# A change to a kernel

A Trainium2 kernel in raw Bass. Each change is traced through the code before it is run; then its result is given, and at the end why.

## The inputs

The reference program's inputs, by name, type and shape:

~~~text
L0_attn_x: float32 [2, 2048, 256]
L0_attn_Wq: float32 [256, 2048]
L0_attn_Wk: float32 [256, 2048]
L0_attn_Wv: float32 [256, 2048]
L0_attn_Wo: float32 [2048, 256]
L0_attn_betas: float32 [1, 16, 1, 128]
L0_ffn_gate_w: float32 [32, 256]
L0_ffn_gate_bias: float32 [32]
L0_ffn_w1: float32 [32, 256, 128]
L0_ffn_w2: float32 [32, 128, 256]
L0_ffn_w3: float32 [32, 256, 128]
L0_ffn_shared_gate: float32 [256, 256]
L0_ffn_shared_up: float32 [256, 256]
L0_ffn_shared_down: float32 [256, 256]
~~~

## The kernel

This version passes the check below. Parts that the changes do not touch are left out, as marked.

~~~python
import math
import concourse.bass as bass
from concourse import mybir
from contextlib import ExitStack
fp32 = mybir.dt.float32
fp32r = mybir.dt.float32r
u32 = mybir.dt.uint32
i32 = mybir.dt.int32
ALU = mybir.AluOpType
ACT = mybir.ActivationFunctionType
AX = mybir.AxisListType
B, S, D = 2, 2048, 256
H, DK = 16, 128
SEG = 64
BLK = 2 * SEG
NBLK = S // BLK
NC = D // 128
HG = 4
NG = H // HG
T = HG * B
ZC = DK + 1
E, F, FS = 32, 128, 256
GR, GE = 4, 8
TOPK = 4
N = B * S
PIECES = H
QR = SEG // PIECES
CAP = 2 * (256 * TOPK // E)
ROW = D + E
# ... lines 30 to 42 left out
def link_on(eng, sem, base, noted=None):
    count = [0]
    def link(ins, alone=False):
# ... lines 46 to 51 left out
def layer(nc, ctx, io, scratch, out):
    def sb(name, shape, dt=fp32):
        return ctx.enter_context(nc.sbuf_tensor(name, shape, dt))
    def sem(name):
        return ctx.enter_context(nc.semaphore(name))
# ... lines 57 to 59 left out
    TG = 2
    NTG = NBLK // TG
    FRONT = 4
    PART = (NBLK - 3) * BLK // 2
    RB = 8
    MB = 4
    FC = FS // 128
    QUARTERS = N // QUART
    YB = 4
    NK = NBLK // YB
    NT = NBLK * NG
# ... lines 71 to 75 left out
    WR, WC = 4, 2
    GO, PLACE = [0, 1, 3, 2], [0, 1, 2, 1]
# ... lines 78 to 84 stand in the diff
            size = math.prod(shape[1:])
# ... lines 86 to 95 left out
        w_hi, w_lo = (first.enter_context(nc.sbuf_tensor(name, [128, NG, 3, NC, HG * DK], fp32r))
                      for name in ("w_hi", "w_lo"))
    shared_place = sb("shared_place", [128, 2 * NG * 3 * NC * HG * DK])
    with ExitStack() as first:
        xt_hi, xt_lo = (first.enter_context(nc.sbuf_tensor(name, [128, NC, 2, BLK], fp32r))
                        for name in ("xt_hi", "xt_lo"))
        step_place = first.enter_context(nc.sbuf_tensor("step_place", [128, STEP_PLACE], fp32))
        att_hi, att_lo = (first.enter_context(
            nc.sbuf_tensor(name, [128, PIECES, 3, B * 2 * MR], fp32r)) for name in ("att_hi", "att_lo"))
        wo = first.enter_context(nc.sbuf_tensor("wo", [128, WR, 2, D], fp32r))
        behind = first.enter_context(nc.sbuf_tensor("behind", [128, CAP + 1 + NP], fp32))
    expert_place = sb("expert_place", [128, 2 * NC * 2 * BLK + STEP_PLACE + 6 * PIECES * B * MR * 2
                                       + 2 * WR * D + CAP + 1 + NP])
# ... lines 109 to 114 stand in the diff
    sil = take([128, FC, TG * B * BLK])
    sh = take([128, FC, TG * B * BLK])
    xt = take([128, 5 * TG, NC, B, BLK])
    acc = take([128, NBLK, B, D])
# ... lines 119 to 127 left out
    first_kept = shared_place[:, NG * 3 * NC * HG * DK + PART:NG * 3 * NC * HG * DK + PART + CAP]
    flat_toks = toks[:, :, :].rearrange("p e c -> p (e c)")
    at = 2 * CAP + 2 * BLK
    mid, mid_kept = flat_toks[0:B * E, 0:at], flat_toks[0:B * E, at:at + CAP]
# ... lines 132 to 140 left out
    w2 = we[:, :, EB * NC * 2 * F:EB * (NC * 2 * F + D)].rearrange("p i (e d) -> p i e d", e=EB)
# ... lines 142 to 148 stand in the diff
    pickv = rows_place[0:B * E, at:at + BLK]
# ... lines 150 to 167 left out
    am = [take([128, 2, HG, DK]), take([128, 1, HG, DK])]
# ... lines 169 to 174 stand in the diff
    x_cols = turned[:, :]
    x1t = turned[:, :].rearrange("p (c b t) -> p c b t", c=NC, b=B)
# ... lines 177 to 179 left out
    at = 2 * NC * 2 * BLK + STEP_PLACE
# ... lines 181 to 184 left out
    wo_fourth = expert_place[:, at:at + WR * D]
# ... lines 186 to 192 stand in the diff
    zero = sb("zero", [128, ZEROS])
# ... lines 194 to 207 left out
    wsum = sb("wsum", [128, 3, B])
    desc = sb("desc", [B * E, BLK])
# ... lines 210 to 213 left out
    yt = expert_place[:, 0:NBLK * B * D].rearrange("p (n b d) -> p n b d", n=NBLK, b=B)
    def bank(name):
        return ctx.enter_context(nc.psum_tensor(name, [128, 512], fp32))
    bank_p = [bank("bank_p0"), bank("bank_p1")]
    bank_a, bank_v = bank("bank_a"), bank("bank_v")
# ... lines 219 to 225 left out
    names = ("w_hi_done w_lo_done bt_arrived bt_exp bt_ready bt_stored "
             "rows_arrived ident_ready "
             "gw_arrived gwt_mm gwt_ready const_ready zero_ready zeroed desc_ready "
             "x_arrived xres_arrived x_normed xt_mm xt_hi_ready xt_lo_ready "
# ... lines 230 to 241 stand in the diff
             "wc_ready y_added out_stored").split()
# ... lines 243 to 251 stand in the diff
    FIRST = [[1, 2, 0]] + [[1, 0, 2]] * (NG - 1)
# ... lines 253 to 260 left out
    GATE_STEPS, PICK_STEP, STATS_STEPS, NEWTONS = 20, 15, 5, 3
    LN_STEPS = STATS_STEPS + 3 * NEWTONS
# ... lines 263 to 279 stand in the diff
        return [t[:, :, PLACE[n % NG], :].rearrange("p a (b s m) -> p b s a m", b=B, s=2)[:, :, seg, :, :]
# ... lines 281 to 283 left out
    def _(sp):
        def load_w(g):
            for m in FIRST[g]:
                if g:
                    sp.wait_ge(w_arrived[m], 16 * g)
                w = io[("Wq", "Wk", "Wv")[m]].rearrange("(c p) n -> p c n", p=128)
                sp.dma_start(w_land[:, g, m, :, :], w[:, :, GO[g] * HG * DK:(GO[g] + 1) * HG * DK]
                             ).then_inc(w_arrived[m], 16)
        def load_betas(n):
            if n:
                sp.wait_ge(s["vb_ready"], 2 * n)
            g = n % NG
# ... lines 296 to 320 stand in the diff
            for q in range(4):
                b, part = divmod(q, 2)
                at = b * S + part * PART
                sp.dma_start(first_picks[q * E:(q + 1) * E, :], scratch["picks"][:, at:at + PART]
                             ).then_inc(s["picks_arrived"], 16)
        def body(blk, first, last):
# ... lines 327 to 329 left out
# ... lines 330 to 342 stand in the diff
# ... lines 343 to 363 left out
# ... lines 364 to 369 stand in the diff
# ... lines 370 to 383 left out
        def load_res(half):
# ... lines 385 to 391 stand in the diff
            for b, g, seg, p in parts():
# ... lines 393 to 409 stand in the diff
            sp.wait_ge(s["pickv_ready"], blk + 1)
            for b in range(B):
                at = b * S + (blk - 1) * BLK
# ... lines 413 to 419 left out
        def load_batch(i):
            e = slice(i * EB, (i + 1) * EB)
            for which, n in enumerate(("w1", "w3")):
                sp.dma_start(w13[:, i, :, :, which, :].rearrange("p e c f -> p (e c) f"),
                             io[n][e].rearrange("e (c p) f -> p (e c) f", p=128)
                             ).then_inc(we_arrived[i], 16)
            sp.dma_start(w2[:, i, :, :], io["w2"][e].rearrange("e p d -> p e d")
                         ).then_inc(we_arrived[i], 16)
# ... lines 428 to 434 stand in the diff
                sp.dma_start(t[:, :, :], io[n].rearrange("(c p) f -> p c f", p=128)
                             ).then_inc(s2["shared_arrived"], 16)
            load_columns(0)
            load_columns(1)
        def more_columns():
            sp.wait_ge(s["v_mm"], 2 * (NT - NG + 3))
            load_columns(2)
# ... lines 442 to 487 stand in the diff
# ... lines 488 to 500 left out
        for half in range(2):
            rows = ROWS[half]
            nc.gpsimd.affine_select(out=mask[rows, :], in_=mask[rows, :], compare_op=ALU.is_ge,
                                    fill=MASKED, base=0, pattern=[[-1, SEG]],
# ... lines 505 to 512 stand in the diff
# ... lines 513 to 525 left out
        nc.gpsimd.iota(junk[:, :], pattern=[[0, NB], [128, 2]], base=N, channel_multiplier=1,
                       allow_small_or_imprecise_dtypes=True).then_inc(s2["id_ready"], 1)
        nc.gpsimd.memset(first_half[:, :], 0.0).then_inc(s2["id_ready"], 1)
        pool.wait_ge(s2["id_ready"], 2)
        nc.gpsimd.memset(first_half[HALF[0], :], 1.0).then_inc(s2["id_ready"], 1)
        nc.gpsimd.iota(spare[:, :], pattern=[[1, CAP]], base=0, channel_multiplier=0,
# ... lines 532 to 547 stand in the diff
                hi, lo, copy = att_parts(n, seg)
                nc.gpsimd.tensor_tensor(lo, copy, hi.bitcast(fp32), ALU.subtract
                                        ).then_inc(s["att_split"], 1)
        def load_wo(k):
# ... lines 552 to 561 stand in the diff
                n = blk * NG + g
                nxt = not (last and g == NG - 1)
                pool.wait_ge(s["s_max"], n + 1)
                nc.gpsimd.tensor_tensor(sm[:, :, :], sm[:, :, :],
                                        smx[:, :].unsqueeze(2).to_broadcast([128, T, SEG]),
                                        ALU.subtract).then_inc(s["s_shifted"], 1)
                if n >= 2:
# ... lines 569 to 581 stand in the diff
                    for seg in range(2):
                        values_kept(n + 1, seg)
                    for seg in range(2):
# ... lines 585 to 599 stand in the diff
# ... lines 600 to 634 left out
    def _(act):
# ... lines 636 to 682 left out
        def read_out(n, seg):
# ... lines 684 to 693 left out
            ins.then_inc(s["am_ready"], 1)
        def attended(n):
            blk, g = divmod(n, NG)
            half = 2 * blk - (2, 1, 1, 0)[g]
# ... lines 698 to 704 stand in the diff
                got = seg_bank[seg][:, :].rearrange("p (b a m) -> p b a m", b=B, a=PIECES)
# ... lines 706 to 717 stand in the diff
# ... lines 718 to 724 left out
        nc.scalar.activation(gwt[:, :, :], bank_s[:, 0:NC * E], ACT.Copy
# ... lines 726 to 731 stand in the diff
        for i in range(1, 3):
# ... lines 733 to 739 stand in the diff
                n = blk * NG + g
                nxt = not (last and g == NG - 1)
# ... lines 742 to 754 left out
# ... lines 755 to 763 stand in the diff
                if g == 3 and not first:
# ... lines 765 to 783 left out
        def logits_exp(blk):
            act.wait_ge(s["lg_mm"], blk)
            nc.scalar.activation(eg[:, :, :], bank_a[:, 0:B * E], ACT.Exp, scale=-1.0
                                 ).then_inc(s["lg_exp"], 1)
        def side_x1t(blk):
            act.wait_ge(s["x1t_mm"], blk)
            act.wait_ge(s["xt_lo_ready"], min(blk + 2, NBLK))
            if blk > NBLK - 2:
                act.wait_ge(s["x1t_stored"], 16 * (blk - 1))
                act.wait_ge(s["lg_mm"], blk - 1)
            nc.scalar.activation(turned[:, :], bank_a[:, :], ACT.Copy).then_inc(s["x1t_ready"], 1)
        def shared_silu(g, fc):
            act.wait_ge(s2["g_mm"], FC * g + fc + 1)
            if g:
                act.wait_ge(s2["sh_ready"], FC * (g - 1) + fc + 1)
            nc.scalar.activation(sil[:, fc, :], bank_g[fc][:, :], ACT.Silu
# ... lines 800 to 815 stand in the diff
# ... lines 816 to 847 left out
# ... lines 848 to 854 stand in the diff
# ... lines 855 to 914 left out
        def delta(n, seg, more=True):
# ... lines 916 to 956 left out
        def out_add(k, bank=bank_v):
# ... lines 958 to 964 left out
            nc.vector.tensor_tensor(rows, rows, bank[:, 0:D], ALU.add).then_inc(s["out_added"], 1)
        def x1_rows(blk):
            return [x_half[(2 * (blk - 1) + f) % 3] for f in range(2)]
        def x1_stats(blk):
            dve.wait_ge(s["out_added"], 2 * QS * blk if blk < NBLK else SLOTS - QS + 1)
            norm_stats(ln_x1, x1_rows(blk), "ln2_step", (blk - 1) * LN_STEPS)
        def x1_newton(blk, first_round, rounds):
# ... lines 972 to 980 stand in the diff
            return link_on(dve, s["gate_step"], (blk - 1) * GATE_STEPS + before, s["dve_noted"])
# ... lines 982 to 1017 left out
        def gate_picks(blk):
# ... lines 1019 to 1023 left out
# ... lines 1024 to 1035 stand in the diff
            dve.wait_ge(s["pickt_mm"], blk)
            dve.wait_ge(s["desc_ready"], B + blk - 1)
            if NBLK - 2 <= blk < NBLK:
                at = 2 * CAP + (blk - NBLK + 2) * BLK
# ... lines 1040 to 1063 left out
        done_rounds = [0]
        def earliest(count):
            for _ in range(count):
                first_earliest(done_rounds[0])
                done_rounds[0] += 1
# ... lines 1069 to 1083 left out
        for seg in range(2):
# ... lines 1085 to 1095 left out
        def shared_mul(g, fc):
            dve.wait_ge(s2["sil_ready"], FC * g + fc + 1)
            dve.wait_ge(s2["u_mm"], FC * g + fc + 1)
            if g:
                dve.wait_ge(s2["d_mm"], TG * g)
            nc.vector.tensor_tensor(sh[:, fc, :], sil[:, fc, :], bank_u[fc][:, :], ALU.mult
                                    ).then_inc(s2["sh_ready"], 1)
# ... lines 1103 to 1105 left out
            nc.vector.tensor_tensor(a, a, bank_d[k][:, :], ALU.add).then_inc(s2["acc_ready"], 1)
        link = link_on(dve, s2["top_step"], 0)
        def top8(out, values, r):
            link(nc.vector.max(out[:, 8 * r:8 * r + 8], values))
            link(nc.vector.match_replace(out=values, in_to_replace=out[:, 8 * r:8 * r + 8],
                                         in_values=values, imm_value=-1.0))
        dve.wait_ge(s["const_ready"], 3)
        dve.wait_ge(s["bt_stored"], 32)
        def body(blk, first, last):
            for g in range(NG):
# ... lines 1116 to 1147 left out
                    x1_newton(blk, 2, 1)
# ... lines 1149 to 1155 stand in the diff
                state(n, g, 0)
# ... lines 1157 to 1189 left out
                    x1_newton(blk, 0, 1)
# ... lines 1191 to 1197 stand in the diff
                    state_last(n, g, 1)
                    state(n, g, 1)
        def gate(blk):
# ... lines 1201 to 1205 left out
            gate_picks(blk)
# ... lines 1207 to 1223 stand in the diff
        rows = x_half[(2 * NBLK - 1) % 3]
        nc.vector.tensor_tensor(rows, rows, bank_v[:, 0:D], ALU.add).then_inc(s["out_added"], 1)
        x1_stats(NBLK)
# ... lines 1227 to 1239 stand in the diff
                                        mid_kept[b * E:(b + 1) * E, :])
# ... lines 1241 to 1251 stand in the diff
                shared_mul(2, 0)
# ... lines 1253 to 1320 left out
        for i in range(NP + 3):
# ... lines 1322 to 1333 left out
            if i < NP:
                if i % 2 == 0:
                    same_tokens(i // 2)
# ... lines 1337 to 1344 stand in the diff
            nc.vector.tensor_tensor(a, a, y, ALU.add).then_inc(s2["y_added"], 1)
# ... lines 1346 to 1363 left out
    def _(pe):
        mm = nc.tensor.matmul
        def x_transposes(bank=bank_a):
# ... lines 1367 to 1461 left out
        def attended_transposes(n):
            for seg in range(2):
                pe.wait_ge(s["att_summed"], 2 * n + seg + 1)
                if seg and n >= 2:
                    pe.wait_ge(s["out_added"], 2 * n - 2)
                out = seg_bank[seg][:, :].rearrange("p (b a j q) -> p b a j q", b=B, j=HG, q=QR)
                t = am[0][:, n % 2] if seg == 0 else am[1][:, 0]
                for j in range(HG):
                    ins = nc.tensor.transpose(out[:, :, :, j, :], t[:, j, :], by_piece[seg][:, :])
                ins.then_inc(s["att_mm"], 1)
        def probability_transposes(n):
            pe.wait_ge(s["p_ready"], n + 1)
            for j in range(HG):
                ins = nc.tensor.transpose(
                    bank_s[:, j * BLK:(j + 1) * BLK],
# ... lines 1477 to 1500 stand in the diff
            for b in range(B):
                for c in range(NC):
                    ins = mm(bank_a[:, b * E:(b + 1) * E], x1t[:, c, b, :], gwt[:, c, :],
                             start=c == 0, stop=c == NC - 1)
            ins.then_inc(s["lg_mm"], 1)
        def pick_transposes(blk):
            pe.wait_ge(s["gate_step"], GATE_STEPS * (blk - 1) + PICK_STEP)
            nc.tensor.transpose(bank_a[0:B * E, 0:BLK], pick[:, :, :].rearrange("p b e -> p (b e)"),
                                ident[:, :]).then_inc(s["pickt_mm"], 1)
# ... lines 1510 to 1527 left out
        for seg in range(2):
# ... lines 1529 to 1537 left out
        def shared_half(g, fc, which):
            w, bank_w, done = ((sg, bank_g, "g_mm"), (su, bank_u, "u_mm"))[which]
            if g:
                pe.wait_ge(s2["sil_ready"] if which == 0 else s2["sh_ready"], FC * (g - 1) + fc + 1)
            x = xt[:, TG * XSLOT[g]:TG * XSLOT[g] + TG]
            for c in range(NC):
                ins = mm(bank_w[fc][:, :], w[:, c, fc * 128:(fc + 1) * 128],
                         x[:, :, c, :, :].rearrange("p n b t -> p n (b t)"),
                         start=c == 0, stop=c == NC - 1)
# ... lines 1547 to 1553 stand in the diff
            pe.wait_ge(s2["sh_ready"], FC * g + FC)
            for k in range(TG):
                if g:
                    pe.wait_ge(s2["acc_ready"], TG * (g - 1) + k + 1)
                for b in range(B):
                    for fc in range(FC):
                        col = (k * B + b) * BLK
                        ins = mm(bank_d[k][:, b * D:(b + 1) * D], sh[:, fc, col:col + BLK],
                                 sd[:, fc, :], start=fc == 0, stop=fc == FC - 1)
                ins.then_inc(s2["d_mm"], 1)
# ... lines 1564 to 1616 left out
        def body(blk, first, last):
            for g in range(NG):
# ... lines 1619 to 1622 left out
                if nxt:
# ... lines 1624 to 1627 left out
                    for h in range(2):
                        pe.wait_ge(s["ksig_ready"], 2 * n + h + 1)
                        project_t(h, gn, 1).then_inc(s["k_mm"], 1)
                        if h == 0 and n >= 3:
                            pe.wait_ge(s["att_summed"], 2 * n)
                            project_out(2 * n - 5)
                else:
# ... lines 1635 to 1642 stand in the diff
# ... lines 1643 to 1689 left out
# ... lines 1690 to 1720 stand in the diff
# ... lines 1721 to 1746 left out
def build(nc, args, out):
    io = dict(zip(("x", "Wq", "Wk", "Wv", "Wo", "betas", "gate_w", "gate_bias", "w1", "w2", "w3",
                   "shared_gate", "shared_up", "shared_down"), args))
    scratch = {
        "x1": nc.dram_tensor("x1_rows", (NBLK, 128, B * D), fp32).ap(),
        "x1t": nc.dram_tensor("x1_normed_t", (NBLK, 128, NC * B * BLK), fp32).ap(),
        "rows": nc.dram_tensor("expert_rows", (N + CAP, ROW), fp32).ap(),
        "picks": nc.dram_tensor("picks", (E, N), fp32).ap(),
        "wo": nc.dram_tensor("wo_parts", (128, H, 2, D), fp32r).ap(),
# ... lines 1756 to 1787 left out
~~~

## The check

Each version is built for the chip and then run in the instruction-level simulator with its race detector on. The run must end, and the outputs must be finite and agree with the reference within bounds. A version can fail by a data race, a semaphore race, a deadlock, NaN or inf, wrong values, a read of memory that it has not written, or a refusal by the build. The simulator fills memory that was never written with NaN and refuses most reads of bytes that still belong to an earlier tile.

## Change 1, to the kernel above

~~~diff
--- before.py
+++ after.py
@@ -78,7 +78,6 @@
     MR = HG * QR
     QS = PIECES // WR
     SLOTS = 2 * NBLK * QS
-    MID_THEN = 3
     def carve(region):
         at = [0]
         def take(shape, dt=fp32):
@@ -109,6 +108,9 @@
     w_land = shared_place[:, NG * 3 * NC * HG * DK:].rearrange(
         "p (g m c n) -> p g m c n", g=NG, m=3, c=NC)
     take = carve(shared_place)
+    ACC_LAST = 2 * NC * FS + FC * D + 2 * FC * TG * B * BLK + 5 * TG * NC * B * BLK + (NBLK - YB) * B * D
+    MERGES = ACC_LAST + YB * B * D + E * CAP
+    ROWS_IN = MERGES + MB * 3 * 128 + 4 * D
     sg = take([128, NC, FS])
     su = take([128, NC, FS])
     sd = take([128, FC, D])
@@ -142,7 +144,8 @@
     take = carve(step_place)
     rows_place = sb("rows_place", [128, 3 * D + B * ROW + BLK + 3 * B * E])
     x_half = [rows_place[:, i * D:(i + 1) * D] for i in range(3)]
-    xrow = rows_place[:, 3 * D:3 * D + B * ROW].rearrange("p (b d) -> p b d", b=B)
+    xrow = rows_place[:, 3 * D:3 * D + 2 * D].rearrange("p (f d) -> p f d", f=2)
+    xw = rows_place[:, 5 * D:5 * D + B * E].rearrange("p (b e) -> p b e", b=B)
     gw, betas = rows_place[0:E, 0:D], rows_place[0:H, D:D + DK]
     bt = rows_place[0:H, D + DK:D + 2 * DK], rows_place[0:H, D + 2 * DK:D + 3 * DK]
     at = 3 * D + B * ROW
@@ -169,6 +172,7 @@
     rd = take([128, 2, 2 * HG])
     mask = take([128, SEG])
     ident = sb("ident", [128, 128])
+    by_half = ident[:, :].rearrange("p (g u i) -> p u g i", g=2, u=2 * B)
     by_piece = [take([128, 128]) for i in range(2)]
     turned = sb("turned", [128, NC * B * BLK])
     x_in = turned[:, :].rearrange("p (b d) -> p b d", b=B)
@@ -186,7 +190,15 @@
     wo_more = att_lo[:, :, :, :].rearrange("p a g m -> p (a g m)")
     wo_raw = [wo_land[:, i * WR * D:(i + 1) * WR * D] for i in range(3)] + [
         wo_fourth]
-    wo_parts = [wo[:, :, :, :], wo_more[:, WR * D:3 * WR * D].rearrange("p (i w d) -> p i w d", i=WR, w=2)]
+    def pieces(t):
+        return t.rearrange("p (i w d) -> p i w d", i=WR, w=2)
+    size = 2 * WR * D
+    wo_parts = [wo[:, :, :, :], pieces(wo_more[:, WR * D:3 * WR * D]),
+                pieces(att_hi[:, :, :, :].rearrange("p a g m -> p (a g m)")[:, 0:size]), wo[:, :, :, :]]
+    last_hi, last_lo = (t[:, :, :, :, :].rearrange("p g m c n -> p (g m c n)") for t in (w_hi, w_lo))
+    at = NG * 3 * NC * HG * DK
+    wo_last = [pieces(last_hi[:, at - size:at])] + [
+        pieces(last_lo[:, i - at:i - at + size]) for i in (ACC_LAST, MERGES, ROWS_IN)]
     ln_x, ln_x1 = [{part: sb(f"{part}_{of}", [128, B] + width) for part, width in
                     (("st", [6]), ("mv", [2]), ("v", []), ("rs", []), ("a", []), ("b", []))}
                    for of in ("x", "x1")]
@@ -230,12 +242,12 @@
              "q_mm k_mm v_mm s_mm kt_mm pt_mm numk_mm numq_mm upd_mm av_mm att_mm "
              "q_raw q_parts q_sig k_raw k_parts k_sig v_ready vb_ready vo_ready ksig_ready "
              "s_masked s_max s_shifted s_exp s_inv p_ready pt_ready "
-             "rdk_ready rdq_ready mem3_ready wo_used wo_moved wo_split att_split out_added x_turned dl_ready am_ready mem_ready att_summed att_ready "
+             "rdk_ready rdq_ready mem3_ready wo_used wo_moved wo_split weights_stored att_split out_added x_turned dl_ready am_ready mem_ready att_summed att_ready "
              "x1_normed x1_stored x1t_mm x1t_ready x1t_stored lg_mm lg_exp "
              "row_stored pickt_mm pickv_ready pickv_stored picks_arrived list_step lists_kept ln1_step ln2_step gate_step "
              "dve_noted").split()
     s = {n: sem(n) for n in names}
-    names2 = ("last_row_stored shared_arrived id_ready "
+    names2 = ("last_moved shared_arrived id_ready "
              "top_step sel_mm idx_ready toks_stored toks_arrived ident_kept merge_ready hits_ready "
              "target_step out_idx_ready g_mm u_mm sil_ready sh_ready d_mm acc_ready "
              "added t_mm rt_ready h_mm silu_ready hh_ready ht_mm ht_ready y_mm ys_ready m_mm yo_ready "
@@ -243,9 +255,10 @@
     s2 = {n: sem("p2_" + n) for n in names2}
     w_arrived = [sem(f"w_arrived{m}") for m in range(3)]
     wo_arrived = sem("wo_arrived")
+    wo_landed = [sem(f"wo_landed{c}") for c in range(2)]
     we_arrived = [sem(f"we_arrived{i}") for i in range(NB)]
     gathered = [sem(f"gathered{p}") for p in range(NP)]
-    xt_arrived = [sem(f"xt_arrived{g}") for g in range(NTG)]
+    xt_arrived = {g: sem(f"xt_arrived{g}") for g in (1, 2, 4, 5, 6, 7)}
     acc_arrived = [sem(f"acc_arrived{k}") for k in range(NK)]
     ROUNDS = CAP // 8
     ROWS = [slice(0, SEG), slice(SEG, BLK)]
@@ -263,17 +276,11 @@
     def blocks(eng, body):
         for blk in range(NBLK):
             body(blk, blk == 0, blk == NBLK - 1)
-    row_parts = scratch["rows"][0:N, :].rearrange("(b n s f g i) d -> b n g s i f d", b=B, s=2, f=2, g=2, i=MR)
+    row_parts = scratch["rows"][0:N, 0:D].rearrange("(b n s f g i) d -> b n g s i f d", b=B, s=2, f=2, g=2, i=MR)
     def parts():
         return [(b, g, seg, slice(((2 * g + b) * 2 + seg) * MR, ((2 * g + b) * 2 + seg + 1) * MR))
                 for b in range(B) for g in range(2) for seg in range(2)]
-    def store_last(eng, queue, b):
-        o = out.rearrange("b (n s f g i) d -> b n g s i f d", s=2, f=2, g=2, i=MR)
-        for k in range(NBLK - TG, NBLK):
-            eng.wait_ge(s2["acc_ready"], k + 1)
-            for b1, g, seg, p in parts():
-                if b1 == b:
-                    queue.dma_start(o[b, k, g, seg], acc[p, k, :, :]).then_inc(s2["out_stored"], 16)
+    weight_parts = scratch["rows"][0:N, D:ROW].rearrange("(b n p) e -> n p b e", b=B, p=BLK)
     def maps(t, n, h):
         return t[:, 0:2 + n % 2:1 + n % 2, HB * h:HB * h + HB, :, :].rearrange("p s j b t -> p s (j b t)")
     def att_parts(n, seg):
@@ -296,25 +303,31 @@
             sp.dma_start(beta_rows[:, :, :].rearrange("p j d -> p (j d)"),
                          scratch["betas"][HG * GO[g]:HG * GO[g] + HG, :].rearrange("h d -> (h d)").unsqueeze(0)
                          .to_broadcast([128, HG * DK])).then_inc(s["rows_arrived"], 16)
+        def land_wo(c):
+            sp.dma_start(wo_raw[c].rearrange("p (h n) -> p h n", h=WR),
+                         io["Wo"].rearrange("(h p) n -> p h n", p=128)[:, WR * c:WR * (c + 1), :]
+                         ).then_inc(wo_landed[c // 2], 16)
         def store_wo(c):
             sp.wait_ge(s["wo_split"], 2 * c + 2)
-            sp.dma_start(scratch["wo"][:, c * WR:(c + 1) * WR, :, :].bitcast(fp32), wo_parts[c % 2].bitcast(fp32)
+            sp.dma_start(scratch["wo"][:, c * WR:(c + 1) * WR, :, :].bitcast(fp32), wo_parts[c].bitcast(fp32)
                          ).then_inc(s["wo_moved"], 16)
         x_blocks = io["x"].rearrange("b (n p) d -> n p b d", p=BLK)
         sp.dma_start(x_in, x_blocks[0]).then_inc(s["x_arrived"], 16)
         load_w(0)
         sp.dma_start(gw, io["gate_w"]).then_inc(s["gw_arrived"], 16)
-        for c in range(QS):
-            sp.dma_start(wo_raw[c].rearrange("p (h n) -> p h n", h=WR),
-                         io["Wo"].rearrange("(h p) n -> p h n", p=128)[:, WR * c:WR * (c + 1), :]
-                         ).then_inc(s["wo_moved"], 16)
+        sp.wait_ge(s["gw_arrived"], 16)
+        land_wo(0)
+        land_wo(1)
+        load_w(1)
         sp.wait_ge(s["bt_ready"], 2)
         sp.dma_start(scratch["betas"], bt[1]).then_inc(s["bt_stored"], 16)
-        load_w(1)
+        land_wo(2)
+        land_wo(3)
         sp.wait_ge(s["bt_stored"], 16)
         load_betas(0)
         sp.dma_start(gbias[:, :, :], io["gate_bias"].unsqueeze(0).unsqueeze(0)
                      .to_broadcast([128, B, E])).then_inc(s["bt_stored"], 16)
+        store_wo(0)
         def load_picks():
             sp.wait_ge(s["pickv_stored"], 16 * B * (NBLK - 3))
             sp.wait_ge(s["v_mm"], 2 * (NT - NG + 1))
@@ -330,13 +343,12 @@
             load_betas(n + 1)
             if first:
                 load_x(1)
-                for g in range(2, NG):
-                    load_w(g)
-                store_wo(0)
+                load_w(2)
                 store_wo(1)
-                load_res(0)
+                load_w(3)
                 store_wo(2)
                 store_wo(3)
+                load_res(0)
                 zero_part(0)
                 spare = scratch["rows"][N:N + CAP, :].rearrange("n d -> (n d)").rearrange(
                     "(p k m) -> p k m", p=128, k=4)
@@ -364,6 +376,8 @@
             if not first:
                 store_columns(blk)
             load_res(2 * blk + 1)
+            if not first:
+                store_rows(blk)
         def load_x(blk):
             if blk == 1:
                 sp.wait_ge(s["xt_mm"], 1)
@@ -385,7 +399,7 @@
             blk, f = divmod(half, 2)
             if half >= 3:
                 sp.wait_ge(s["x1_normed"], (half - 3) // 2 + 1)
-                sp.wait_ge(s["x1_stored"], 32 * ((half - 3) // 2 + 1))
+                sp.wait_ge(s["x1_stored"], 256 * ((half - 3) // 2 + 1))
             else:
                 sp.wait_ge(s["gwt_mm"], 1)
             x = io["x"].rearrange("b (n s f g i) d -> b n f g s i d", n=NBLK, s=2, f=2, g=2)
@@ -393,17 +407,24 @@
                 sp.dma_start(x_half[half % 3][p, :], x[b, blk, f, g, seg]).then_inc(s["xres_arrived"], 16)
         def at(ap, blk):
             return ap[blk - 1:blk] if isinstance(blk, int) else ap[bass.ds(blk - 1, 1)]
+        def store_half(half):
+            blk, f = divmod(half, 2)
+            x1 = scratch["x1"].rearrange("n (s f g i) (b d) -> n f b g s i d", s=2, f=2, g=2, b=B)
+            for b, g, seg, p in parts():
+                sp.dma_start(x1[blk, f, b, g, seg], x_half[half % 3][p, :]).then_inc(s["x1_stored"], 16)
         def store_x1(blk):
-            sp.wait_ge(s["out_added"], 2 * QS * blk if blk < NBLK else SLOTS - QS + 1)
+            sp.wait_ge(s["out_added"], 2 * QS * blk)
             for f in range(2):
-                sp.dma_start(scratch["x1"][blk - 1][:, f * D:(f + 1) * D],
-                             x_half[(2 * (blk - 1) + f) % 3]).then_inc(s["x1_stored"], 16)
+                store_half(2 * (blk - 1) + f)
         def store_columns(blk):
             sp.wait_ge(s["x1t_ready"], blk)
             sp.dma_start(at(scratch["x1t"], blk).rearrange("n p d -> p (n d)"),
                          turned[:, :]).then_inc(s["x1t_stored"], 16)
         def store_routing(blk):
             sp.wait_ge(s["gate_step"], GATE_STEPS * blk)
+            sp.dma_start(weight_parts[blk - 1], xw).then_inc(s["weights_stored"], 16)
+        def store_rows(blk):
+            sp.wait_ge(s["x1_normed"], blk)
             for b, g, seg, p in parts():
                 sp.dma_start(row_parts[b, blk - 1, g, seg], xrow[p, :, :]).then_inc(s["row_stored"], 16)
         def store_picks(blk):
@@ -428,7 +449,8 @@
         def load_columns(g):
             r = slice(g * TG, (g + 1) * TG)
             sp.dma_start(xt[:, XSLOT[g] * TG:(XSLOT[g] + 1) * TG].rearrange("p n a b c -> p n (a b c)"),
-                         scratch["x1t"][r].rearrange("n p d -> p n d")).then_inc(xt_arrived[g], 16)
+                         scratch["x1t"][r].rearrange("n p d -> p n d")
+                         ).then_inc(s2["shared_arrived"] if g == 0 else xt_arrived[2 if g == 3 else g], 16)
         def shared_loads():
             sp.wait_ge(s["v_mm"], 2 * (NT - NG + 2))
             for t, n in ((sg, "shared_gate"), (su, "shared_up"), (sd, "shared_down")):
@@ -442,46 +464,53 @@
             load_columns(3)
         blocks(sp, body)
         sp.wait_ge(s["v_mm"], 2 * NT)
+        sp.wait_ge(s["att_ready"], 2 * NT)
+        for i in range(2):
+            load_batch(i)
+        sp.wait_ge(s["out_added"], SLOTS - QS)
+        store_half(2 * NBLK - 2)
+        load_batch(2)
+        store_routing(NBLK - 1)
+        sp.wait_ge(s["out_added"], SLOTS - QS + 1)
+        store_half(2 * NBLK - 1)
+        for i in range(3, 5):
+            load_batch(i)
+        store_columns(NBLK)
+        sp.wait_ge(s["wo_used"], SLOTS)
         sp.wait_ge(s["lists_kept"], 1)
-        sp.wait_ge(s["x1_stored"], 32 * (NBLK - 1))
+        sp.wait_ge(s["x1_stored"], 256 * NBLK)
         for k in range(NK - 1):
             load_blocks(acc, "x1", k, acc_arrived)
-        sp.wait_ge(s["att_ready"], 2 * NT)
-        for i in range(5):
-            load_batch(i)
-        store_x1(NBLK)
+        store_routing(NBLK)
         for i in range(5, NB):
             load_batch(i)
-        store_columns(NBLK)
         sp.wait_ge(s["x1t_stored"], 16 * NBLK)
-        sp.wait_ge(s["x1_stored"], 32 * NBLK)
         load_blocks(acc, "x1", NK - 1, acc_arrived)
         sp.wait_ge(s2["u_mm"], 4 * FC)
         load_columns(4)
         for g in range(5, NTG):
             sp.wait_ge(s2["added"], 64 * (g - 4))
             load_columns(g)
-        y = scratch["y"][0:N, :].rearrange("(b n s f g i) d -> b f g s i n d", b=B, s=2, f=2, g=2, i=MR)
-        o = out.rearrange("b (n s f g i) d -> b f g s i n d", s=2, f=2, g=2, i=MR)
+        y = scratch["y"][0:N, :].rearrange("(b n p) d -> p n b d", b=B, p=BLK)
+        o = out.rearrange("b (n p) d -> p n b d", p=BLK)
         sp.wait_ge(s2["h_mm"], NP)
         sp.wait_ge(s2["added"], 16 * NP)
-        for k in range(1, NK, 2):
-            n = slice((k - 1) * YB, (k + 1) * YB)
-            for b, g, seg, p in parts():
-                for f in range(2):
-                    sp.dma_start(yt[p, n, f, :], y[b, f, g, seg][:, n, :]).then_inc(acc_arrived[k], 16)
+        for k in range(NK):
+            for b in range(B):
+                sp.dma_start(yt[:, k * YB:(k + 1) * YB, b, :], y[:, k * YB:(k + 1) * YB, b, :]
+                             ).then_inc(acc_arrived[k], 16)
         def store(lo, hi):
-            for b, g, seg, p in parts():
-                for f in range(2):
-                    sp.dma_start(o[b, f, g, seg][:, lo:hi, :], acc[p, lo:hi, f, :]
-                                     ).then_inc(s2["out_stored"], 16)
+            for b in range(B):
+                sp.dma_start(o[:, lo:hi, b, :], acc[:, lo:hi, b, :]).then_inc(s2["out_stored"], 16)
         for k in range(NK - 1):
             sp.wait_ge(s2["y_added"], k + 1)
             store(k * YB, (k + 1) * YB)
         sp.wait_ge(s2["y_added"], NK)
         store((NK - 1) * YB, NBLK - TG)
-        store_last(sp, sp, 0)
-        sp.wait_ge(s2["out_stored"], 16 * (16 * NK + 8 * TG))
+        for k in range(NBLK - TG, NBLK):
+            sp.wait_ge(s2["acc_ready"], k + 1)
+            store(k, k + 1)
+        sp.wait_ge(s2["out_stored"], 16 * B * (NK + TG))
     @block.gpsimd
     def _(pool):
         nc.gpsimd.memset(ident[:, :], 0.0).then_inc(s["ident_ready"], 1)
@@ -505,8 +534,7 @@
                                     channel_multiplier=1).then_inc(s["const_ready"], 1)
         pool.wait_ge(s["const_ready"], 3)
         for b in range(B):
-            nc.gpsimd.iota(desc[b * E:(b + 1) * E, :], pattern=[[-MR, 2], [-S, B], [-SEG, 2], [-1, MR]],
-                           base=N - 2 * MR * b,
+            nc.gpsimd.iota(desc[b * E:(b + 1) * E, :], pattern=[[-1, BLK]], base=N - b * S,
                            channel_multiplier=0, allow_small_or_imprecise_dtypes=True
                            ).then_inc(s["desc_ready"], 1)
         def values_kept(n, seg):
@@ -532,16 +560,24 @@
                        allow_small_or_imprecise_dtypes=True).then_inc(s2["id_ready"], 1)
         pool.wait_ge(s2["id_ready"], 4)
         pool.wait_ge(s["zero_ready"], 2)
+        def wo_high(c):
+            pool.wait_ge(wo_landed[c // 2], 32)
+            pool.wait_ge(s["wo_split"], 2 * c)
+            if c == 3:
+                pool.wait_ge(s["wo_moved"], 16)
+            nc.gpsimd.tensor_copy(wo_parts[c][:, :, 0, :], wo_raw[c].rearrange("p (i d) -> p i d", i=WR)
+                                  ).then_inc(s["wo_split"], 1)
+        def wo_low(c):
+            pool.wait_ge(s["wo_split"], 2 * c + 1)
+            nc.gpsimd.tensor_tensor(wo_parts[c][:, :, 1, :],
+                                    wo_raw[c].rearrange("p (i d) -> p i d", i=WR),
+                                    wo_parts[c][:, :, 0, :].bitcast(fp32), ALU.subtract
+                                    ).then_inc(s["wo_split"], 1)
+        wo_low(0)
         for seg in range(2):
             values_kept(0, seg)
         for seg in range(2):
             values_attended(0, seg)
-        def wo_low(c):
-            pool.wait_ge(s["wo_split"], 2 * c + 1)
-            nc.gpsimd.tensor_tensor(wo_parts[c % 2][:, :, 1, :],
-                                    wo_raw[c].rearrange("p (i d) -> p i d", i=WR),
-                                    wo_parts[c % 2][:, :, 0, :].bitcast(fp32), ALU.subtract
-                                    ).then_inc(s["wo_split"], 1)
         def attended_low(n):
             for seg in range(2):
                 pool.wait_ge(s["att_ready"], 2 * n + seg + 1)
@@ -552,10 +588,13 @@
             if k:
                 pool.wait_ge(s["wo_used"], k)
             else:
-                pool.wait_ge(s["wo_moved"], 32 * QS)
+                pool.wait_ge(s["wo_moved"], 16 * QS)
             pool.dma_start(wo[:, :, :, :], scratch["wo"][:, k % QS * WR:(k % QS + 1) * WR, :, :]
                            ).then_inc(wo_arrived, 16)
-        wo_low(0)
+        def load_last(c):
+            pool.wait_ge(s["v_mm"], 2 * NT)
+            pool.dma_start(wo_last[c], scratch["wo"][:, c * WR:(c + 1) * WR, :, :]
+                           ).then_inc(s2["last_moved"], 16)
         wo_low(1)
         def body(blk, first, last):
             for g in range(NG):
@@ -569,13 +608,17 @@
                     load_wo(2 * n - 4)
                 if n:
                     attended_low(n - 1)
+                if n == 0:
+                    for c in range(2, QS):
+                        wo_high(c)
+                        wo_low(c)
+                if not nxt:
+                    for c in range(QS):
+                        load_last(c)
                 pool.wait_ge(s["s_inv"], 2 * n + 2)
                 nc.gpsimd.tensor_tensor(sm[:, :, :], sm[:, :, :],
                                         sinv[:, :].unsqueeze(2).to_broadcast([128, T, SEG]),
                                         ALU.mult).then_inc(s["p_ready"], 1)
-                if n == 0:
-                    wo_low(2)
-                    wo_low(3)
                 if n >= 2:
                     load_wo(2 * n - 3)
                 if nxt:
@@ -585,15 +628,13 @@
                         values_attended(n + 1, seg)
         blocks(pool, body)
         attended_low(NT - 1)
-        for k in range(SLOTS - QS, SLOTS):
-            load_wo(k)
-        for n in range(NBLK - 2, NBLK):
-            pool.wait_ge(s["gate_step"], GATE_STEPS * (n + 1))
-            for b, g, seg, p in parts():
-                pool.dma_start(row_parts[b, n, g, seg], xrow[p, :, :]
-                               ).then_inc(s2["last_row_stored"], 16)
-        pool.wait_ge(s["row_stored"], 128 * (NBLK - 2))
-        pool.wait_ge(s2["last_row_stored"], 256)
+        pool.wait_ge(s["x1_normed"], NBLK)
+        for b, g, seg, p in parts():
+            pool.dma_start(row_parts[b, NBLK - 1, g, seg], xrow[p, :, :]
+                           ).then_inc(s2["last_moved"], 16)
+        pool.wait_ge(s["row_stored"], 128 * (NBLK - 1))
+        pool.wait_ge(s["weights_stored"], 16 * NBLK)
+        pool.wait_ge(s2["last_moved"], 16 * QS + 128)
         pool.wait_ge(s["zeroed"], 16 * (NBLK + 1))
         pool.wait_ge(s2["top_step"], 4 * ROUNDS + 4)
         pool.dma_start(scratch["toks"], idxf[:, 2, :]).then_inc(s2["toks_stored"], 16)
@@ -698,7 +739,7 @@
             if half >= 0:
                 act.wait_ge(s["wo_used"], QS * (half + 1))
             if n == 0:
-                act.wait_ge(s["wo_moved"], 32 * QS)
+                act.wait_ge(s["wo_moved"], 16 * QS)
             for seg in range(2):
                 act.wait_ge(s["att_mm"], 2 * n + seg + 1)
                 hi, _, copy = att_parts(n, seg)
@@ -706,12 +747,10 @@
                 nc.scalar.activation(hi, got, ACT.Copy)
                 nc.scalar.activation(copy, got, ACT.Copy).then_inc(s["att_ready"], 1)
         def wo_high(c):
-            act.wait_ge(s["wo_moved"], 16 * QS)
+            act.wait_ge(wo_landed[c // 2], 32)
             if c:
                 act.wait_ge(s["wo_split"], 2 * c)
-            if c >= 2:
-                act.wait_ge(s["wo_moved"], 16 * (QS + 2))
-            nc.scalar.activation(wo_parts[c % 2][:, :, 0, :], wo_raw[c].rearrange("p (i d) -> p i d", i=WR),
+            nc.scalar.activation(wo_parts[c][:, :, 0, :], wo_raw[c].rearrange("p (i d) -> p i d", i=WR),
                                  ACT.Copy).then_inc(s["wo_split"], 1)
         split_hi(0, 0)
         xt_hi_part(1)
@@ -726,6 +765,7 @@
                              ).then_inc(s["gwt_ready"], 1)
         for seg in range(2):
             values(0, seg)
+        wo_high(0)
         split_hi(1, 0)
         for h in range(2):
             queries(0, h)
@@ -733,7 +773,6 @@
             split_hi(1, i)
         for h in range(2):
             key_rows(0, h)
-        wo_high(0)
         wo_high(1)
         def body(blk, first, last):
             for g in range(NG):
@@ -755,9 +794,6 @@
                 if nxt:
                     for h in range(2):
                         queries(n + 1, h)
-                if n == 0:
-                    wo_high(2)
-                    wo_high(3)
                 if first and g + 2 < NG:
                     split_hi(g + 2, 1)
                     split_hi(g + 2, 2)
@@ -800,16 +836,17 @@
                                  ).then_inc(s2["sil_ready"], 1)
         blocks(act, body)
         attended(NT - 1)
+        for g, fc in ((0, 1), (1, 0), (1, 1)):
+            shared_silu(g, fc)
+        side_x1t(NBLK)
+        shared_silu(2, 0)
+        logits_exp(NBLK)
+        act.wait_ge(s["wo_used"], SLOTS)
         for part in (0, 2):
             ins = nc.scalar.activation(merge[:, :, part, CAP:128],
                                        ident[:, CAP:128].unsqueeze(1).to_broadcast([128, MB, CAP]),
                                        ACT.Copy)
         ins.then_inc(s2["ident_kept"], 1)
-        for g, fc in ((0, 1), (1, 0), (1, 1)):
-            shared_silu(g, fc)
-        side_x1t(NBLK)
-        shared_silu(2, 0)
-        logits_exp(NBLK)
         for g, fc in ((2, 1), (3, 0), (3, 1)):
             shared_silu(g, fc)
         def columns(p):
@@ -848,7 +885,6 @@
         for g in range(FRONT, NTG):
             for fc in range(FC):
                 shared_silu(g, fc)
-        store_last(act, act, 1)
     @block.vector
     def _(dve):
         def split_lo(g, i):
@@ -972,9 +1008,7 @@
             norm_newton(ln_x1, rounds, "ln2_step",
                         (blk - 1) * LN_STEPS + STATS_STEPS + 3 * first_round)
         def x1_apply(blk):
-            if blk == NBLK:
-                dve.wait_ge(s2["last_row_stored"], 128)
-            elif blk > 1:
+            if blk > 1:
                 dve.wait_ge(s["row_stored"], 128 * (blk - 1))
             norm_apply(ln_x1, xrow, x1_rows(blk), "x1_normed")
         def gate_link(blk, before):
@@ -1024,12 +1058,14 @@
             link(v.tensor_scalar(pick[:, :, :], trp[:, :, 0:E], BIG, None, ALU.is_equal))
         def gate_weights(blk):
             link, v = gate_link(blk, PICK_STEP), nc.vector
+            if blk > 1:
+                dve.wait_ge(s["weights_stored"], 16 * (blk - 1))
             link(v.tensor_tensor(wsel[:, :, :], score[:, :, :], pick[:, :, :], ALU.mult))
             link(v.tensor_reduce(wsum[:, 0, :], wsel[:, :, :], axis=AX.X, op=ALU.add))
             link(v.tensor_scalar_add(wsum[:, 1, :], wsum[:, 0, :], 1e-20))
             link(v.reciprocal(wsum[:, 2, :], wsum[:, 1, :]))
             for b in range(B):
-                ins = v.tensor_scalar(xrow[:, b, D:ROW], wsel[:, b, :], wsum[:, 2, b:b + 1], 2.0,
+                ins = v.tensor_scalar(xw[:, b, :], wsel[:, b, :], wsum[:, 2, b:b + 1], 2.0,
                                       ALU.mult, ALU.mult)
             link(ins)
         def picks(blk):
@@ -1149,7 +1185,7 @@
                 if first and g == 0:
                     split_lo(1, 2)
                 if last:
-                    earliest((1, 1, 0, 0)[g])
+                    earliest((1, 1, 0, 2)[g])
                 state_last(n, g, 0)
                 if nxt:
                     sigma_k(n + 1, 1)
@@ -1191,7 +1227,7 @@
                 if g == 2 and blk > 1:
                     picks(blk - 1)
                 if last:
-                    earliest((0, 2, 1, 1)[g])
+                    earliest((0, 2, 1, 3)[g])
                 if g == 2 and not last:
                     xt_lo_part(blk + 2)
                 if nxt:
@@ -1207,17 +1243,9 @@
             gate_weights(blk)
         blocks(dve, body)
         attended(NT - 1)
+        shared_mul(0, 0)
         out_add(SLOTS - QS - 1, bank_o)
         gate(NBLK - 1)
-        shared_mul(0, 0)
-        earliest(ROUNDS + 1)
-        dve.wait_ge(s["list_step"], 2 * ROUNDS)
-        for q in range(4):
-            b, part = divmod(q, 2)
-            ins = nc.vector.tensor_copy(mid[b * E:(b + 1) * E, part * CAP:(part + 1) * CAP],
-                                        first_kept[q * E:(q + 1) * E, :])
-        ins.then_inc(s["lists_kept"], 1)
-        picks(NBLK - 1)
         shared_mul(0, 1)
         dve.wait_ge(s["wo_used"], SLOTS)
         dve.wait_ge(s["xres_arrived"], 128 * 2 * NBLK)
@@ -1227,13 +1255,19 @@
         x1_newton(NBLK, 0, NEWTONS)
         x1_apply(NBLK)
         shared_mul(1, 0)
+        earliest(2 * ROUNDS - done_rounds[0])
+        dve.wait_ge(s["list_step"], 2 * ROUNDS)
+        for q in range(4):
+            b, part = divmod(q, 2)
+            ins = nc.vector.tensor_copy(mid[b * E:(b + 1) * E, part * CAP:(part + 1) * CAP],
+                                        first_kept[q * E:(q + 1) * E, :])
+        ins.then_inc(s["lists_kept"], 1)
+        picks(NBLK - 1)
         dve.wait_ge(s["pickv_ready"], NBLK)
         dve.wait_ge(s["lists_kept"], 1)
-        for r in range(MID_THEN):
-            top8(mid_kept, mid, r)
         gate(NBLK)
         shared_mul(1, 1)
-        for r in range(MID_THEN, ROUNDS):
+        for r in range(ROUNDS):
             top8(mid_kept, mid, r)
         for b in range(B):
             ins = nc.vector.tensor_copy(last_picks[:, b * CAP:(b + 1) * CAP],
@@ -1241,11 +1275,11 @@
         link(ins)
         picks(NBLK)
         dve.wait_ge(s["pickv_ready"], NBLK + 1)
-        for k in range(NK - 1):
-            dve.wait_ge(acc_arrived[k], 16)
         for r in range(ROUNDS):
             top8(sel, last_picks, r)
             if r == 0:
+                for k in range(NK - 1):
+                    dve.wait_ge(acc_arrived[k], 16)
                 for k in range(TG):
                     shared_add(0, k)
             if r == 4:
@@ -1337,8 +1371,7 @@
                 else:
                     targets(i // 2)
         def sum_add(k):
-            dve.wait_ge(acc_arrived[k], 16)
-            dve.wait_ge(acc_arrived[k // 2 * 2 + 1], 16 + 16 * 16)
+            dve.wait_ge(acc_arrived[k], 16 + 16 * B)
             dve.wait_ge(s2["acc_ready"], min((k + 1) * YB, NBLK - TG))
             a = acc[:, k * YB:(k + 1) * YB, :, :].rearrange("p n b d -> p (n b d)")
             y = yt[:, k * YB:(k + 1) * YB, :, :].rearrange("p n b d -> p (n b d)")
@@ -1477,24 +1510,27 @@
                     sm[:, j * B:j * B + B, :].rearrange("p b t -> p (b t)"), ident[:, :])
             ins.then_inc(s["pt_mm"], 1)
         def project_out(k, bank=bank_v, start=True, stop=True):
+            place, arrived, count = ((wo, wo_arrived, 16 * (k + 1)) if k < SLOTS - QS else
+                                     (wo_last[k % QS], s2["last_moved"], 16 * QS))
             half, quarter = divmod(k, QS)
             g = slice(half % 2, half % 2 + 2)
             if quarter == 0:
                 pe.wait_ge(s["att_split"], 4 * (half + 1))
-            pe.wait_ge(wo_arrived, 16 * (k + 1))
+            pe.wait_ge(arrived, count)
             for i in range(WR):
                 a = quarter * WR + i
                 for which, (x, w) in enumerate(((att_hi, 0), (att_hi, 1), (att_lo, 0))):
-                    ins = mm(bank[:, 0:D], x[:, a, g, :].rearrange("p g m -> p (g m)"), wo[:, i, w, :],
+                    ins = mm(bank[:, 0:D], x[:, a, g, :].rearrange("p g m -> p (g m)"), place[:, i, w, :],
                              start=start and i == 0 and which == 0,
                              stop=stop and i == WR - 1 and which == 2)
             ins.then_inc(s["wo_used"], 1)
         def x1_transposes(blk):
             pe.wait_ge(s["x1_normed"], blk)
+            to = bank_a[:, :].rearrange("p (c u f x) -> p c f u x", c=NC, u=2 * B, f=2)
             for c in range(NC):
-                for b in range(B):
-                    ins = nc.tensor.transpose(bank_a[:, (c * B + b) * BLK:(c * B + b + 1) * BLK],
-                                              xrow[:, b, c * 128:(c + 1) * 128], ident[:, :])
+                for f in range(2):
+                    ins = nc.tensor.transpose(to[:, c, f, :, :], xrow[:, f, c * 128:(c + 1) * 128],
+                                              by_half)
             ins.then_inc(s["x1t_mm"], 1)
         def logits(blk):
             pe.wait_ge(s["x1t_ready"], blk)
@@ -1547,7 +1583,7 @@
             ins.then_inc(s2[done], 1)
         def shared_up(g, fc):
             if fc == 0:
-                pe.wait_ge(xt_arrived[g], 16)
+                pe.wait_ge(xt_arrived[2 if g == 3 else g], 32 if g == 3 else 16)
             for which in range(2):
                 shared_half(g, fc, which)
         def shared_down(g):
@@ -1635,8 +1671,7 @@
                     pe.wait_ge(s["att_summed"], 2 * n)
                     project_out(2 * n - 5)
                     pe.wait_ge(s["ksig_ready"], 2 * n + 2)
-                    pe.wait_ge(s2["shared_arrived"], 48)
-                    pe.wait_ge(xt_arrived[0], 16)
+                    pe.wait_ge(s2["shared_arrived"], 64)
                     shared_half(0, 0, 0)
                 if n:
                     attended_transposes(n - 1)
@@ -1690,31 +1725,29 @@
                 if nxt:
                     scores(n + 1, False)
         blocks(pe, body)
+        shared_half(0, 1, 0)
+        attended_transposes(NT - 1)
         k = SLOTS - QS
         project_out(k - 1, bank_o)
-        attended_transposes(NT - 1)
-        shared_half(0, 1, 0)
         shared_half(0, 1, 1)
-        pe.wait_ge(s["att_ready"], 2 * NT)
-        project_out(k, bank_v, True, False)
         pe.wait_ge(xt_arrived[1], 16)
         shared_half(1, 0, 0)
-        project_out(k + 1, bank_v, False, False)
+        pe.wait_ge(s["att_ready"], 2 * NT)
+        for i in range(QS):
+            project_out(k + i, bank_v, i == 0, i == QS - 1)
+        shared_half(1, 0, 1)
         pick_transposes(NBLK - 1)
-        shared_half(1, 0, 1)
-        project_out(k + 2, bank_v, False, False)
         shared_half(1, 1, 0)
-        project_out(k + 3, bank_v, False, True)
-        shared_half(1, 1, 1)
         pe.wait_ge(s["out_added"], k + 1)
-        shared_down(0)
         pe.wait_ge(s["pickv_ready"], NBLK)
         x1_transposes(NBLK)
-        pe.wait_ge(xt_arrived[2], 16)
+        pe.wait_ge(xt_arrived[2], 32)
+        shared_half(1, 1, 1)
         shared_half(2, 0, 0)
         logits(NBLK)
         shared_half(2, 0, 1)
         shared_half(2, 1, 0)
+        shared_down(0)
         pe.wait_ge(s["lg_exp"], NBLK)
         pick_transposes(NBLK)
         shared_half(2, 1, 1)
~~~

### Trace

1. The hunks, in order.
 - MID_THEN goes. ACC_LAST, MERGES and ROWS_IN are added as column offsets in `shared_place`.
 - `xrow` is cut to two D halves, and `xw` is a new weight tile. `by_half` is a permuted view of `ident`.
 - `wo_parts` has four places, the fourth being `wo` again. `wo_last` gives four late places in `w_hi`/`w_lo`.
 - Semaphores: `weights_stored`, `last_moved` and `wo_landed[2]` are new. `xt_arrived` becomes a dict, with g=0 counted on `shared_arrived` and g=3 on `xt_arrived[2]`.
 - The x1 scratch, output and y layouts go to token order. `store_last` goes. `x1_stored` counts 256 per block.
 - SP loads and stores of Wo move. Part of `wo_high` moves to Pool. Last Wo loads go through `load_last`.
 - SP's tail is reordered. `desc` is a plain descending iota.
 - ACT: `wo_high` moves, and `ident_kept` moves behind `wo_used`.
 - DVE: `earliest` counts change, and the tail around `picks(NBLK-1)` is reordered.
 - PE: `project_out` takes `wo_last`, `x1_transposes` uses `by_half`, and the tail is reordered, with `shared_down(0)` later.

2. Columns of `shared_place`. sg, su and sd take 1536, sil and sh 2048, so `xt` spans 3584..8704 and `acc` starts at 8704. ACC_LAST is 8704 + 12*512 = 14848. `at` is 4*3*2*512 = 12288 and `size` is 2048. `wo_last[0]` is 10240..12288 if `w_hi` comes first; `wo_last[1]` is 14848..16896. MERGES is 14848 + 2048 + 2048 = 18944 and ROWS_IN is 18944 + 1536 + 1024 = 21504, ending at 23552 < 24576. Does an `acc` load overwrite them before use? SP now has `sp.wait_ge(s["wo_used"], SLOTS)` before `load_blocks(acc, ...)`. Closed for the acc places. The merge constants wait on the same count in ACT.

3. Does `last_moved` mix two uses? Four `load_last` give 64, and PE waits `16 * QS` = 64. The eight row stores add 128, but only after `x1_normed` reaches NBLK. That needs the final `out_added`, which DVE does after `wo_used` SLOTS, so PE has already passed 64. Pool's total is 64 + 128, as written. Closed by `pool.wait_ge(s["x1_normed"], NBLK)`.

4. Other merged counts. `shared_arrived` gets 3*16 + 16 = 64, and PE waits 64. `xt_arrived[2]` gets 16 for g=2 and 16 for g=3, and both consumers wait 32. `wo_landed[0]` gets chunks 0 and 1 and both users wait 32. Each wait takes the whole sum. `x1_stored`: 8 parts * 2 halves * 16 = 256. Closed.

5. `wo_moved` no longer counts loads, so its total is 64, matching `16 * QS`. Pool's `wo_high(3)` overwrites `wo`, which `store_wo(0)` reads, after `pool.wait_ge(s["wo_moved"], 16)`. Can another store's increments meet this 16? By then `wo_split` is at least 6, so `store_wo(1)` (needs 4) and `store_wo(2)` (needs 6) may be in flight. No printed line makes SP wait for store 0 before it issues store 1. The Trainium skill's DMA page states that completion is not FIFO per issuing engine, and that two in-flight DMAs on one semaphore can fill each other's count. The old wait for `16 * (QS + 2)` covered every increment possible at c = 2. This stays a possible semaphore race, dependent on which stores are in flight.

6. `by_half` and token order. Partition p of `x_half` is ((2g+b)*2+seg)*16+i, and the token is seg*64+f*32+g*16+i. Splitting `ident` columns as g, u=(b,seg), i and iterating u, g, i gives columns in order (b, seg, g, i). The output `to[:, c, f]` has u with stride 64, f with stride 32, x = (g,i). So the column is b*128 + seg*64 + f*32 + g*16 + i, which is token order. It agrees with `desc` = N - b*S - t and with `weight_parts`. Closed.

7. `xw` takes 64 columns from 5*D, inside the former `xrow` span 3D..3D+2*288, since 512 + 64 = 576 exactly. Overwrite before store? `dve.wait_ge(s["weights_stored"], 16 * (blk - 1))` holds it; store blk follows `gate_step` blk. Closed.

8. The DVE tail. After the body: `attended(NT - 1)`, `shared_mul(0, 0)`, `out_add(...)`, `gate(NBLK - 1)`, `shared_mul(0, 1)`, last out_adds, `x1_apply(NBLK)`, then `shared_mul(1, 0)`, then `earliest(...)`, the copies for `lists_kept`, and only then `picks(NBLK - 1)`. `shared_mul(1, 0)` has `if g: dve.wait_ge(s2["d_mm"], TG * g)`, which is `d_mm` >= 2.

9. Who raises `d_mm`? Only `shared_down`, once per k, twice per call. So 2 needs all of `shared_down(0)`. PE's new tail reads: `project_out` of the last four, `shared_half(1, 0, 1)`, `pick_transposes(NBLK - 1)`, `shared_half(1, 1, 0)`, `pe.wait_ge(s["out_added"], k + 1)`, `pe.wait_ge(s["pickv_ready"], NBLK)`, `x1_transposes(NBLK)`, ..., `shared_half(2, 1, 0)`, `shared_down(0)`. PE must therefore pass `pickv_ready` >= 16 before it starts `shared_down(0)`.

10. Who takes `pickv_ready` to 16? Its increment is in left-out lines, but the printed waits fix the count: storing picks of blk waits `blk + 1`, and DVE itself waits `NBLK` right after `picks(NBLK - 1)` and `NBLK + 1` right after `picks(NBLK)`. The body runs `picks(blk - 1)` at g == 2 for blk = 2..15, so picks 1..14, leaving 15. The sixteenth comes from `picks(15)`, which follows `shared_mul(1, 0)` on DVE.

11. Could an earlier call satisfy either wait? Before the change, `shared_down(0)` stood before the `pickv_ready` wait, and `picks(NBLK - 1)` stood before `shared_mul(1, 0)`; the first of these orders alone would break the cycle. Now both have moved the wrong way. DVE waits for `d_mm` 2, PE waits for `pickv_ready` 16, and each increment lies behind the other's wait in its own in-order stream. No other engine raises `d_mm`.

12. Do the engines reach these waits? PE's earlier waits need `att_ready` 2*NT, `sil_ready` and `last_moved` 64; DVE's need `wo_used` SLOTS and `x1_normed` inputs. SP's `store_routing(NBLK - 1)` follows `gate(NBLK - 1)`, which needs `logits` of that block, issued in the body. DVE's `gate(NBLK-1)` is fed up to the pick step, and nothing there needs `shared_down(0)`. Even an earlier stall would still be a hang.

13. Weighing. The cycle of steps 8 to 11 holds on every schedule. The `wo_moved` wait of step 5 comes earlier in time but depends on overlap and on how the check treats increments from one queue. The forecast is a deadlock in the tail between DVE and PE, with a semaphore race on `wo_moved` as runner-up.

Verdict before the run: it deadlocks (chance of passing: 4 in 100).

### Result

The version failed with a semaphore race.

~~~text
SemaphoreRace: Pool (I-1265) waits for semaphore $153 wo_moved >= 16, which can be met by SP (I-74) (incremented it to 16) and also by SP (I-74) (incremented it to 16), SP (I-94) (incremented it to 48): on hardware the wait may pass after either.
~~~

## Trying a fix

Step 5 found it: Pool's `wo_high(3)` waits `wo_moved` >= 16, which SP's I-74 or I-74 with I-94 can meet. Waiting for all three startable stores, 48, closes it. Steps 8 to 11's cycle and `attended_transposes(NT - 1)` before `project_out(k - 1, bank_o)` need reordering too.

~~~diff
--- before.py
+++ after.py
@@ -565,5 +565,5 @@
             pool.wait_ge(s["wo_split"], 2 * c)
             if c == 3:
-                pool.wait_ge(s["wo_moved"], 16)
+                pool.wait_ge(s["wo_moved"], 16 * (QS - 1))
             nc.gpsimd.tensor_copy(wo_parts[c][:, :, 0, :], wo_raw[c].rearrange("p (i d) -> p i d", i=WR)
                                   ).then_inc(s["wo_split"], 1)
@@ -1727,7 +1727,7 @@
         blocks(pe, body)
         shared_half(0, 1, 0)
-        attended_transposes(NT - 1)
         k = SLOTS - QS
         project_out(k - 1, bank_o)
+        attended_transposes(NT - 1)
         shared_half(0, 1, 1)
         pe.wait_ge(xt_arrived[1], 16)
@@ -1740,4 +1740,5 @@
         shared_half(1, 1, 0)
         pe.wait_ge(s["out_added"], k + 1)
+        shared_down(0)
         pe.wait_ge(s["pickv_ready"], NBLK)
         x1_transposes(NBLK)
@@ -1748,5 +1749,4 @@
         shared_half(2, 0, 1)
         shared_half(2, 1, 0)
-        shared_down(0)
         pe.wait_ge(s["lg_exp"], NBLK)
         pick_transposes(NBLK)
~~~

Store 3 needs `wo_split` 8, after Pool's wait, so 48 is complete. `attended_transposes(63)` waits `out_added` 124, which needs `project_out(123)`; that now comes first. `shared_down(0)` needs only `sh_ready` 2 and releases DVE before `pickv_ready` 16. Remaining risks are SP reaching store 2 behind left-out waits, and the early `shared_half(0, 1, 0)` writing a bank whose last reader is not printed. A pass is somewhat more likely than not. Chance of passing: 62 in 100.

The patched version passed the check.

The run confirms that the patched version passes the whole check, simulator only, not on a chip. It does not test the four hunks apart, so neither stall is proven. The race is cured with more order than `wo` needs: Pool also waits for stores 1 and 2, which do not read `wo`, so their overlap with its write goes. The change's early `attended_transposes(NT - 1)` and its late `shared_down(0)` are given up too. Both risks named in the forecast rested on left-out lines.

## Why change 1 failed

The rule is that increments ordered after neither a wait nor the increments it counts must not be able to meet it. Before the change, the wait for `16 * (QS + 2)` at c = 2 came before store 2 could start, and store 3 came later still.

A chip could be harmed: by the Trainium skill's DMA page, DMAs in flight on one semaphore can fill each other's count. Pool could then overwrite `wo` while store 0 reads it. That harm was not run.

For the two tail stalls the rule is that, where a wait needs work of the waiting engine itself, directly or through other engines, that work must stand before the wait in the engine's in-order stream.

The trace in hindsight. Step 5 found the reported race, but called it dependent on overlap, and step 13 ranked a tail deadlock above it. The Pool wait stands at `n == 0`, and missing order alone decides the check.

The cycle of steps 8 to 11 follows from the printed waits and order, with the increment of `pickv_ready` inferred from them since its line is left out, but no run showed it. The patched version lacks it, since `shared_down(0)` now precedes the `pickv_ready` wait.

Step 12 said that the engines reach those waits and missed an earlier stall. In `attended_transposes(NT - 1)`, `pe.wait_ge(s["out_added"], 2 * n - 2)` asks for 124. The 124th add is `out_add(SLOTS - QS - 1, bank_o)`, whose product comes from a `project_out` that the change issued afterwards. The patched version puts it first again, as before the change. No run showed this stall either.

To carry over. When a wait's count is below the sum of all increments that may already be issued on its semaphore, list those that it does not count. Each must be ordered after the wait or after the increments that the wait counts, or must not be able to meet the wait in their place. One that is ordered after neither and can meet the wait in their place is a race, to be ranked before any hang later in the program. When a producer is moved behind another call on the same engine, put numbers into that call's own waits.
